# Attention scores as row-tiled K=64 matmuls: dense kT in place of block-diagonal kblk, two units scored per step, head order and semaphore counts adjusted

A Trainium2 kernel in raw Bass, reviewed for correctness before it was run.

## The reference

~~~python
import numpy as np
import jax
import jax.numpy as jnp
def _softmax(x, axis=-1):
    return jax.nn.softmax(x, axis=axis)
def _gelu(x):
    return jax.nn.gelu(x, approximate=True)
def _silu(x):
    return jax.nn.silu(x)
def _sigmoid(x):
    return jax.nn.sigmoid(x)
def _layernorm(x, axis=-1, eps=1e-05):
    m = jnp.mean(x, axis=axis, keepdims=True)
    v = jnp.var(x, axis=axis, keepdims=True)
    return (x - m) / jnp.sqrt(v + eps)
def _scatter_add(tgt, idx, src, axis=0):
    return tgt.at[idx].add(src)
def _segment_sum(src, seg, n):
    return jax.ops.segment_sum(src, seg, n)
kernel_name = 'mk_flamingo_gated_d1_seqx_r4_635fb9'
def setup_inputs(seed: int=0):
    np.random.seed(seed)
    _w = jnp.asarray
    def _rec_inputs():
        import jax
        import jax.numpy as jnp
        _rk = jax.random.key(seed)
        x = -0.0002928 + 1 * jax.random.normal(jax.random.fold_in(_rk, 1), (32, 128, 512), jnp.float32)
        _lenS = 128 - jax.random.randint(jax.random.fold_in(_rk, 7), (32,), 0, max(1, 128 // 4) + 1, jnp.int32)
        _lenS2 = 128 - jax.random.randint(jax.random.fold_in(_rk, 8), (32,), 0, max(1, 128 // 4) + 1, jnp.int32)
        _ctx_512P = jax.random.normal(jax.random.fold_in(_rk, 11), (32, 16, 128), jnp.float32)
        _ctx_512c = jax.random.dirichlet(jax.random.fold_in(_rk, 511), 0.3 * jnp.ones((16,), jnp.float32), (32, 128))
        _ctx_512t = jnp.einsum('bsk,bkd->bsd', _ctx_512c, _ctx_512P)
        _ctx_512t = _ctx_512t * jax.lax.rsqrt(jnp.mean(jnp.square(_ctx_512t)) + 1e-12) * 0.953939
        ctx_512 = 0.000227908 + 0.99994 * (_ctx_512t + 0.3 * jax.random.normal(jax.random.fold_in(_rk, 611), (32, 128, 128), jnp.float32))
        _g = jax.random.normal(jax.random.fold_in(_rk, 9001), (2, 1), jnp.float32)
        _g = jnp.sign(_g) * jnp.maximum(jnp.abs(_g), 1.0) + (_g == 0) * 1.0
        g_xattn = _g[0]
        g_ffn = _g[1]
        return (x, ctx_512, g_xattn, g_ffn)
    x, ctx_512, g_xattn, g_ffn = _rec_inputs()
    def _L0_xattn_setup():
        import jax, jax.numpy as jnp
        import numpy as np
        B, S, L = (2, 256, 256)
        DIM_Q, H, K, D_C, D_CQ, R = (512, 16, 128, 128, 384, 64)
        def _rope_tables(seq_len, dim, dtype):
            inv_freq = 1.0 / 10000.0 ** (jnp.arange(0, dim, 2, dtype=dtype) / dim)
            t = jnp.arange(seq_len, dtype=dtype)
            freqs = t[:, None] * inv_freq[None, :]
            sin = jnp.repeat(jnp.sin(freqs), 2, axis=-1)
            cos = jnp.repeat(jnp.cos(freqs), 2, axis=-1)
            return (sin, cos)
        def _rotate_half(x):
            h = x.shape[-1] // 2
            return jnp.concatenate([-x[..., h:], x[..., :h]], axis=-1)
        key = jax.random.key(seed)
        ks = jax.random.split(key, 8)
        s_in = 1.0 / np.sqrt(DIM_Q)
        s_k = 1.0 / np.sqrt(K)
        s_cq = 1.0 / np.sqrt(D_CQ)
        s_c = 1.0 / np.sqrt(D_C)
        return {'hidden_q': jax.random.normal(ks[0], (B, S, DIM_Q), jnp.float32), 'kv_c': jax.random.normal(ks[1], (B, L, D_C), jnp.float32), 'Wq': jax.random.normal(ks[2], (H * K, DIM_Q), jnp.float32) * s_in, 'w_kc_q': jax.random.normal(ks[3], (H, K, D_CQ), jnp.float32) * s_k, 'w_kc_kv': jax.random.normal(ks[4], (H, K, D_C), jnp.float32) * s_k, 'W_qr': jax.random.normal(ks[5], (H, D_CQ, R), jnp.float32) * s_cq / np.sqrt(R), 'W_kr': jax.random.normal(ks[6], (H, D_C, R), jnp.float32) * s_c, 'Wo': jax.random.normal(ks[7], (DIM_Q, H * K), jnp.float32) * s_k}
    _L0_xattn_all = _L0_xattn_setup()
    _L0_xattn_in = {k: v for k, v in _L0_xattn_all.items() if k in ('Wq', 'w_kc_q', 'w_kc_kv', 'W_qr', 'W_kr', 'Wo')}
    del _L0_xattn_all
    def _L0_ffn_setup():
        import jax, jax.numpy as jnp
        import numpy as np
        B, S, D = (4, 1024, 512)
        E, K, I, J = (8, 2, 352, 1408)
        CAP_FACTOR = 1.25
        STD = 0.02
        def _moe_routed(x_flat, router, w_up_gate, w_down):
            T, d = x_flat.shape
            logits = jnp.einsum('td,de->te', x_flat, router)
            topk_logits, sel = jax.lax.top_k(logits, K)
            cw = jax.nn.softmax(topk_logits, axis=-1).astype(x_flat.dtype)
            C = int(np.ceil(T * K / E * CAP_FACTOR))
            e_flat = sel.reshape(-1)
            oh = jax.nn.one_hot(e_flat, E, dtype=jnp.int32)
            pos_all = jnp.cumsum(oh, axis=0) - oh
            pos = jnp.take_along_axis(pos_all, e_flat[:, None], axis=1)[:, 0]
            valid = pos < C
            safe_pos = jnp.where(valid, pos, C)
            tok = jnp.repeat(jnp.arange(T), K)
            buf = jnp.zeros((E, C, d), x_flat.dtype).at[e_flat, safe_pos].set(x_flat[tok], mode='drop')
            gate_up = jnp.einsum('ecd,edm->ecm', buf, w_up_gate)
            gate, up = jnp.split(gate_up, [I], axis=-1)
            h = jax.nn.silu(gate) * up
            out_buf = jnp.einsum('eci,eid->ecd', h, w_down)
            gathered = out_buf[e_flat, jnp.minimum(safe_pos, C - 1)]
            gathered = gathered * valid[:, None].astype(x_flat.dtype)
            w = cw.reshape(-1)
            y = jnp.zeros((T, d), x_flat.dtype).at[tok].add(w[:, None] * gathered)
            return y
        def _shared_mlp(x_flat, shared_w_up_gate, shared_w_down):
            gu = jnp.einsum('td,dm->tm', x_flat, shared_w_up_gate)
            gate, up = jnp.split(gu, [J], axis=-1)
            return jnp.einsum('tm,md->td', jax.nn.silu(gate) * up, shared_w_down)
        key = jax.random.key(seed)
        kx, kr, ku, kd, ksu, ksd = jax.random.split(key, 6)
        x = jax.random.normal(kx, (B, S, D), dtype=jnp.float32)
        router = STD * jax.random.truncated_normal(kr, -3, 3, (D, E), dtype=jnp.float32)
        w_up_gate = STD * jax.random.truncated_normal(ku, -3, 3, (E, D, 2 * I), dtype=jnp.float32)
        w_down = STD * jax.random.truncated_normal(kd, -3, 3, (E, I, D), dtype=jnp.float32)
        shared_w_up_gate = STD * jax.random.truncated_normal(ksu, -3, 3, (D, 2 * J), dtype=jnp.float32)
        shared_w_down = STD * jax.random.truncated_normal(ksd, -3, 3, (J, D), dtype=jnp.float32)
        return {'x': x, 'router': router, 'w_up_gate': w_up_gate, 'w_down': w_down, 'shared_w_up_gate': shared_w_up_gate, 'shared_w_down': shared_w_down}
    _L0_ffn_all = _L0_ffn_setup()
    _L0_ffn_in = {k: v for k, v in _L0_ffn_all.items() if k in ('router', 'w_up_gate', 'w_down', 'shared_w_up_gate', 'shared_w_down')}
    del _L0_ffn_all
    return {'x': x, 'ctx_512': ctx_512, 'g_xattn': g_xattn, 'g_ffn': g_ffn, 'L0_xattn_Wq': _L0_xattn_in['Wq'], 'L0_xattn_w_kc_q': _L0_xattn_in['w_kc_q'], 'L0_xattn_w_kc_kv': _L0_xattn_in['w_kc_kv'], 'L0_xattn_W_qr': _L0_xattn_in['W_qr'], 'L0_xattn_W_kr': _L0_xattn_in['W_kr'], 'L0_xattn_Wo': _L0_xattn_in['Wo'], 'L0_ffn_router': _L0_ffn_in['router'], 'L0_ffn_w_up_gate': _L0_ffn_in['w_up_gate'], 'L0_ffn_w_down': _L0_ffn_in['w_down'], 'L0_ffn_shared_w_up_gate': _L0_ffn_in['shared_w_up_gate'], 'L0_ffn_shared_w_down': _L0_ffn_in['shared_w_down']}
def reference(x, ctx_512, g_xattn, g_ffn, L0_xattn_Wq, L0_xattn_w_kc_q, L0_xattn_w_kc_kv, L0_xattn_W_qr, L0_xattn_W_kr, L0_xattn_Wo, L0_ffn_router, L0_ffn_w_up_gate, L0_ffn_w_down, L0_ffn_shared_w_up_gate, L0_ffn_shared_w_down):
    import jax
    import jax.numpy as jnp
    def _L0_xattn_ref(hidden_q, kv_c, Wq, w_kc_q, w_kc_kv, W_qr, W_kr, Wo):
        import jax, jax.numpy as jnp
        import numpy as np
        B, S, L = (2, 256, 256)
        DIM_Q, H, K, D_C, D_CQ, R = (512, 16, 128, 128, 384, 64)
        def _rope_tables(seq_len, dim, dtype):
            inv_freq = 1.0 / 10000.0 ** (jnp.arange(0, dim, 2, dtype=dtype) / dim)
            t = jnp.arange(seq_len, dtype=dtype)
            freqs = t[:, None] * inv_freq[None, :]
            sin = jnp.repeat(jnp.sin(freqs), 2, axis=-1)
            cos = jnp.repeat(jnp.cos(freqs), 2, axis=-1)
            return (sin, cos)
        def _rotate_half(x):
            h = x.shape[-1] // 2
            return jnp.concatenate([-x[..., h:], x[..., :h]], axis=-1)
        b, s, _ = hidden_q.shape
        l = kv_c.shape[1]
        q_hk = (hidden_q @ Wq.T).reshape(b, s, H, K)
        q_big = jnp.einsum('bshk,hkq->bshq', q_hk, w_kc_q)
        sin, cos = _rope_tables(l, D_C, kv_c.dtype)
        kv_rope = kv_c * cos[None] + _rotate_half(kv_c) * sin[None]
        q_r = jnp.einsum('bshq,hqr->bhsr', q_big, W_qr)
        k_r = jnp.einsum('bld,hdr->bhlr', kv_rope, W_kr)
        scores = jnp.einsum('bhsr,bhlr->bhsl', q_r, k_r)
        attn = jax.nn.softmax(scores, axis=-1)
        ctx_c = jnp.einsum('bhsl,bld->bhsd', attn, kv_rope)
        ctx_lat = jnp.einsum('bhsd,hkd->bshk', ctx_c, w_kc_kv)
        out = ctx_lat.reshape(b, s, H * K) @ Wo.T
        return out
    def _L0_ffn_ref(x, router, w_up_gate, w_down, shared_w_up_gate, shared_w_down):
        import jax, jax.numpy as jnp
        import numpy as np
        B, S, D = (4, 1024, 512)
        E, K, I, J = (8, 2, 352, 1408)
        CAP_FACTOR = 1.25
        STD = 0.02
        def _moe_routed(x_flat, router, w_up_gate, w_down):
            T, d = x_flat.shape
            logits = jnp.einsum('td,de->te', x_flat, router)
            topk_logits, sel = jax.lax.top_k(logits, K)
            cw = jax.nn.softmax(topk_logits, axis=-1).astype(x_flat.dtype)
            C = int(np.ceil(T * K / E * CAP_FACTOR))
            e_flat = sel.reshape(-1)
            oh = jax.nn.one_hot(e_flat, E, dtype=jnp.int32)
            pos_all = jnp.cumsum(oh, axis=0) - oh
            pos = jnp.take_along_axis(pos_all, e_flat[:, None], axis=1)[:, 0]
            valid = pos < C
            safe_pos = jnp.where(valid, pos, C)
            tok = jnp.repeat(jnp.arange(T), K)
            buf = jnp.zeros((E, C, d), x_flat.dtype).at[e_flat, safe_pos].set(x_flat[tok], mode='drop')
            gate_up = jnp.einsum('ecd,edm->ecm', buf, w_up_gate)
            gate, up = jnp.split(gate_up, [I], axis=-1)
            h = jax.nn.silu(gate) * up
            out_buf = jnp.einsum('eci,eid->ecd', h, w_down)
            gathered = out_buf[e_flat, jnp.minimum(safe_pos, C - 1)]
            gathered = gathered * valid[:, None].astype(x_flat.dtype)
            w = cw.reshape(-1)
            y = jnp.zeros((T, d), x_flat.dtype).at[tok].add(w[:, None] * gathered)
            return y
        def _shared_mlp(x_flat, shared_w_up_gate, shared_w_down):
            gu = jnp.einsum('td,dm->tm', x_flat, shared_w_up_gate)
            gate, up = jnp.split(gu, [J], axis=-1)
            return jnp.einsum('tm,md->td', jax.nn.silu(gate) * up, shared_w_down)
        b, s, d = x.shape
        x_flat = x.reshape(b * s, d)
        routed = _moe_routed(x_flat, router, w_up_gate, w_down)
        shared = _shared_mlp(x_flat, shared_w_up_gate, shared_w_down)
        return (routed + shared).reshape(b, s, d)
    x = x + jnp.tanh(g_xattn[0]) * _L0_xattn_ref(_layernorm(x, axis=-1), ctx_512, L0_xattn_Wq, L0_xattn_w_kc_q, L0_xattn_w_kc_kv, L0_xattn_W_qr, L0_xattn_W_kr, L0_xattn_Wo)
    x = x + jnp.tanh(g_ffn[0]) * _L0_ffn_ref(_layernorm(x, axis=-1), L0_ffn_router, L0_ffn_w_up_gate, L0_ffn_w_down, L0_ffn_shared_w_up_gate, L0_ffn_shared_w_down)
    return x
_drawn_inputs = setup_inputs
def setup_inputs(seed=0):
    import zlib
    import numpy as np
    out = dict(_drawn_inputs(seed))
    spreads = {}
    factors = {'L0_ffn_router': 4.12, 'L0_ffn_w_up_gate': 3.584, 'L0_ffn_w_down': 3.594}
    for name, (base, spread) in spreads.items():
        noise = np.random.default_rng([zlib.crc32(name.encode()), seed]).standard_normal(out[name].shape)
        drawn = base * np.exp(spread * noise) if base else spread * noise
        out[name] = jnp.asarray(drawn.astype(out[name].dtype))
    for name, factor in factors.items():
        out[name] = (out[name] * factor).astype(out[name].dtype)
    return out
~~~

## The kernel before

This version passed the check below.

Parts that the change does not touch are left out, as marked.

~~~python
from contextlib import ExitStack
import concourse.bass as bass
from concourse import mybir
F32 = mybir.dt.float32
BF16 = mybir.dt.bfloat16
I32 = mybir.dt.int32
ALU = mybir.AluOpType
ACT = mybir.ActivationFunctionType
AX = mybir.AxisListType
P = 128
NB = 32
S = 128
D = 512
KT = D // P
H = 16
R = 64
DQ = 384
NPAIR = H // 2
UPB = 4
NU = NB * UPB
NG = NB // 2
EPS = 1e-5
RSQRT_SEED = float(0x5F3759DF)
RSQRT_OPS = 17
E = 8
I = 352
CAP = 1280
J = 1408
JT = J // P
SLICE = KT * 2 * P + D
PIECE = SLICE // 2
IT = 3
IW = [P, P, I - 2 * P]
XW = KT * 2 * I + IT * D
XPIECE = XW // 4
TPX = CAP // P
NQ = E * TPX // 2
HI, LO = 0, 1
PASSES = ((HI, HI), (HI, LO), (LO, HI))
FIRST_STEP, LOOP_STEP, LOOPS, LAST_STEP = -24, 16, 5, 135
FFN_FIRST = 98
BODY = 16
def build(nc, x, kv_t, kv_n, gates, Wq, w_qk, W_qr, W_kr, w_kv, Wo_t, router, tables, ident, w_shared, w_expert,
          route_const, token_ids, out):
    ctx = ExitStack()
    with ctx:
        def sem(name):
            return ctx.enter_context(nc.semaphore(name))
        def bank(name):
            return ctx.enter_context(nc.psum_tensor(name, [P, 512], F32))
        ARENA = 52900
        arena = ctx.enter_context(nc.sbuf_tensor("arena", [P, ARENA], F32))
        taken = [0]
        def words(n):
            at = taken[0]
            taken[0] += n
            assert taken[0] <= ARENA, taken[0]
            return arena[:, at:at + n]
        def halves(region):
            return region.bitcast(BF16)
        ident_sb = words(P)
        table_sb = words(4 * P)
# ... lines 63 to 73 left out
        bm_at = taken[0]
        B_region = words(2 * KT * H * R // 2)
        B_w = halves(B_region).rearrange("p (l t n) -> p l t n", l=2, t=KT)
        M_region = words(2 * H * D // 2)
        M_w = halves(M_region).rearrange("p (l h n) -> p l h n", l=2, h=H)
        BM_region = arena[:, bm_at:taken[0]]
        k_region = words(2 * NPAIR * 512)
        work_at = taken[0]
        Kr_w = halves(words(H * R)).rearrange("p (l n) -> p l n", l=2)
        q_region = words(2 * NPAIR * 256)
        qT = [halves(q_region[:, g * 2048:(g + 1) * 2048]).rearrange("p (l m n) -> p l m n", l=2, m=NPAIR)
              for g in range(2)]
        kblk = [halves(k_region[:, g * 4096:(g + 1) * 4096]).rearrange("p (l m b n) -> p l m b n", l=2, m=NPAIR, b=2)
                for g in range(2)]
        xT1_region = words(2 * KT * 256)
        xT1 = [halves(xT1_region[:, g * 1024:(g + 1) * 1024]).rearrange("p (l t n) -> p l t n", l=2, t=KT)
               for g in range(2)]
        kvT_region = words(2 * 256)
        kvT = [halves(kvT_region[:, g * 256:(g + 1) * 256]).rearrange("p (l n) -> p l n", l=2) for g in range(2)]
        kvN_region = words(2 * 256)
        kvN = [halves(kvN_region[:, g * 256:(g + 1) * 256]).rearrange("p (l b n) -> p l b n", l=2, b=2)
               for g in range(2)]
        kvT_raw = words(512).rearrange("p (r n) -> p r n", r=2)
        kvN_raw = words(256).rearrange("p (b n) -> p b n", b=2)
        rope_a = words(256)
        rope_b = words(256)
# ... lines 100 to 102 left out
        pT_region = words(512)
        pT = halves(pT_region).rearrange("p (l n) -> p l n", l=2)
        cT_region = words(512)
        cT = halves(cT_region).rearrange("p (l h n) -> p l h n", l=2, h=4)
        neg_max = words(16).rearrange("p (u h) -> p u h", u=4)
        den = words(16).rearrange("p (u h) -> p u h", u=4)
# ... lines 109 to 114 left out
        xT32 = words(2 * D).rearrange("p (b n) -> p b n", b=2)
        xT2 = [halves(words(D)).rearrange("p (l t n) -> p l t n", l=2, t=KT) for _ in range(2)]
        stats = words(4 * 6).rearrange("p (c n) -> p c n", c=4)
        mean = words(4)
# ... lines 119 to 174 left out
        c_bank = bank("c_bank")
        o_bank = [bank("o0"), bank("o1")]
        p_bank = bank("p_bank")
        m_bank = bank("m_bank")
        ab_bank = [score_bank[0], score_bank[1], o_bank[0], o_bank[1]]
        def piece_bank(q):
            return score_bank[1] if q % 2 == 1 and q < 8 else p_bank
        acc_bank = [o_bank[0], o_bank[1], t_bank, c_bank]
        gate_bank = [score_bank[0], p_bank]
        up_bank = [score_bank[1], m_bank]
        xt_bank = [t_bank, c_bank]
        gu_bank = [score_bank[0], score_bank[1]]
        xd_bank = [o_bank[0], o_bank[1]]
        x1_d = nc.dram_tensor("x1_d", [NB, S, D], F32, kind="Internal").ap()
        xn2_d = nc.dram_tensor("xn2_d", [NB, S, D], F32, kind="Internal").ap()
        xT2_d = nc.dram_tensor("xT2_d", [NB, P, 2 * D], BF16, kind="Internal").ap()
        y_d = nc.dram_tensor("y_d", [8, S, D], F32, kind="Internal").ap()
        slot_token_d = nc.dram_tensor("slot_token_d", [E * CAP, 1], I32, kind="Internal").ap()
        xrow_d = nc.dram_tensor("xrow_d", [E * CAP, D], F32, kind="Internal").ap()
        const_in, table_in = sem("const_in"), sem("table_in")
        wa_in = [sem(f"wa_in{i}") for i in range(4)]
        wq_in = [sem(f"wq_in{i}") for i in range(4)]
        kr_in = sem("kr_in")
        wo_in = [sem(f"wo_in{i}") for i in range(4)]
        a_mm, a_hi, a_lo, b_mm, b_hi, b_lo = sem("a_mm"), sem("a_hi"), sem("a_lo"), sem("b_mm"), sem("b_hi"), sem("b_lo")
        kr_hi, kr_lo = sem("kr_hi"), sem("kr_lo")
        wq_hi, wq_lo = sem("wq_hi"), [sem("wq_lo_even"), sem("wq_lo_odd")]
        mf_hi, mf_lo = sem("mf_hi"), sem("mf_lo")
        m_mm, m_hi, m_lo = sem("m_mm"), sem("m_hi"), sem("m_lo")
        tanh_done, kblk_zero = sem("tanh_done"), sem("kblk_zero")
        xln_in, kvt_in, kvn_in = sem("xln_in"), sem("kvt_in"), sem("kvn_in")
        xres_in = [sem("xres_in0"), sem("xres_in1")]
        x1_out = [sem("x1_out0"), sem("x1_out1")]
        xn2_out = [sem("xn2_out0"), sem("xn2_out1")]
        xT2_out = [sem("xT2_out0"), sem("xT2_out1")]
        scored, maxed, exped, inverted, normed = (sem("scored"), sem("maxed"), sem("exped"), sem("inverted"),
                                                  sem("normed"))
        pt_mm, pt_hi, pt_lo = sem("pt_mm"), sem("pt_hi"), sem("pt_lo")
        ct_mm, ct_hi, ct_lo = sem("ct_mm"), sem("ct_hi"), sem("ct_lo")
        o_mm, x1_done = sem("o_mm"), sem("x1_done")
        pr_mm, pr_hi, pr_lo = sem("pr_mm"), sem("pr_hi"), sem("pr_lo")
        ln_mm = {"l1": sem("l1_mm"), "l2": sem("l2_mm")}
        ln_up = {"l1": sem("l1_up"), "l2": sem("l2_up")}
# ... lines 218 to 241 left out
        def wait(eng, s, c, per, it):
            if it is None:
                if c > 0:
                    eng.wait_ge(s, c)
            else:
                assert c > 0
                eng.wait_ge(s, it * per + c)
        def at(c, per, it):
            return c if it is None else it * per + c
        def run_steps(eng, step, last=LAST_STEP):
            for k in range(-12, LOOP_STEP):
                step(k, None)
            with eng.Fori(0, LOOPS) as it:
                for k in range(LOOP_STEP, LOOP_STEP + BODY):
                    step(k, it)
            for k in range(LOOP_STEP + BODY * LOOPS, last + 1):
                step(k, None)
        def within(i, n):
            return 0 <= i < n
        def run_shared(eng, step):
            for v in range(22, 33):
                step(v, None)
            with eng.Fori(0, 2) as it:
                for v in range(33, 55):
                    step(v, it)
            for v in range(77, 89):
                step(v, None)
        def run_experts(eng, step, first=-1):
            for k in range(first, 3):
                step(k, None)
            with eng.Fori(0, 3) as it:
                for k in range(3, 13):
# ... lines 274 to 284 left out
        def _(sp):
# ... lines 286 to 357 left out
            for c in range(4):
                heads = slice(4 * c, 4 * c + 4)
                sp.dma_start(Wq_sb[:, heads, :], Wq_h[:, heads, :]).then_inc(wq_in[c], 16)
            sp.dma_start(kr_stage, W_kr).then_inc(kr_in, 16)
# ... lines 362 to 364 left out
            sp.dma_start(router_sb.rearrange("p (t e) -> p t e", t=KT),
                         router.rearrange("(t p) e -> p t e", t=KT)).then_inc(const_in, 16)
            for h in range(4):
                load_m(h)
            for k in range(-21, -12):
                step(k, None)
            sp.wait_ge(zeroed, 2)
            sp.dma_start(slot_token_d.rearrange("(p c) o -> p (c o)", p=P), zero_ids).then_inc(ids_zero, 16)
            xT2_g = xT2_d.rearrange("(g b) p n -> g p b n", b=4)
            for h in range(4, 8):
                load_m(h)
            run_steps(sp, step, NU - 2)
            sp.wait_ge(scored, NU)
            sp.dma_start(xs[0], xT2_g[0]).then_inc(xs_in[0], 16)
            for k in range(NU - 1, LAST_STEP + 1):
                step(k, None)
            x1_t = x1_d.rearrange("(g b) s d -> g s b d", b=4)
            y_t = y_d.rearrange("(g b) s d -> g s b d", b=4)
            attention_over(sp)
            sp.dma_start(xs[1], xT2_g[1]).then_inc(xs_in[1], 16)
            sp.dma_start(y_sb, x1_t[0]).then_inc(y_in, 16)
            for n in range(12, 2 * JT):
                load_wsh(n)
            sp.wait_ge(gu_mm, 11)
            sp.dma_start(xs[0], xT2_g[2]).then_inc(xs_in[0], 16)
# ... lines 390 to 424 left out
            def shared_step(v, it):
                g, m = v // JT, v % JT
                if v in (28, 32):
                    sp.wait_ge(y_out, 16 * (12 if v == 28 else 16))
                    sp.dma_start(y_sb, y_t[1] if v == 28 else x1_t[2]).then_inc(y_in, 16)
                if 24 <= v < 32:
                    t = v - 24
# ... lines 432 to 450 left out
        def _(pe):
            def step(k, it):
                m = k % 8
                u = k
                if within(u, NU):
                    b, hg = u // 4, u % 4
                    wait(pe, ct_lo, u + 1, 16, it)
                    if hg == 0:
                        wait(pe, x1_done, b - 1, 4, it)
                        if u == 0:
                            pe.wait_ge(m_lo, H)
                    n = 0
                    for h in range(4):
                        for a, w in PASSES:
                            mm = pe.matmul(o_bank[b % 2][:, :], lhsT=cT[:, a, h, :], rhs=M_w[:, w, 4 * hg + h, :],
                                           start=(hg == 0 and n == 0), stop=(hg == 3 and n == 11))
                            n += 1
                    if hg == 3:
                        mm.then_inc(o_mm, 1)
                u = k + 1
                if within(u, NU):
                    g, b = u // 8, u // 4
                    wait(pe, pt_lo, u + 1, 16, it)
                    wait(pe, ct_lo, u, 16, it)
                    if u % 8 == 0:
                        wait(pe, ropeN_step, 6 * (g + 1), 12, it)
                    for n, (a, w) in enumerate(PASSES):
                        mm = pe.matmul(c_bank[:, :], lhsT=kvN[g % 2][:, a, b % 2, :], rhs=pT[:, w, :],
                                       start=(n == 0), stop=(n == 2))
                    mm.then_inc(ct_mm, 1)
                u = k + 2
                if within(u, NU):
                    wait(pe, normed, u + 1, 16, it)
                    wait(pe, pt_lo, u, 16, it)
                    for h in range(4):
                        mm = pe.transpose(t_bank[:, h * S:(h + 1) * S], prob[:, u % 4, h, :], ident_sb)
                    mm.then_inc(pt_mm, 1)
                u = k + 4
                if within(u, NU):
                    g, b, hg = u // 8, u // 4, u % 4
                    wait(pe, exped, u - 1, 16, it)
                    wait(pe, pr_lo, 8 * g + 2 * hg + 2, 16, it)
                    for pr in range(2):
                        mp = 2 * hg + pr
                        for n, (a, w) in enumerate(PASSES):
                            mm = pe.matmul(score_bank[u % 2][:, pr * 256:(pr + 1) * 256],
                                           lhsT=qT[g % 2][:, a, mp, (b % 2) * S:(b % 2 + 1) * S],
                                           rhs=kblk[g % 2][:, w, mp, b % 2, :], start=(n == 0), stop=(n == 2))
                    mm.then_inc(scored, 1)
                q = k + 12
                if within(q, 8 * NG):
                    g, j = q // 8, q % 8
                    wait(pe, pr_lo, q if q >= 8 else q - 1, 16, it)
                    if q in (0, 1):
                        pe.wait_ge(b_lo, 4 + 4 * q)
                    if q == 1:
                        pe.wait_ge(kr_lo, 1)
                    if j == 0:
                        wait(pe, ln_lo["l1"], 2 * (g + 1), 4, it)
                    if j == 1:
                        wait(pe, ropeT_step, 5 * (g + 1), 10, it)
                    for half in range(2):
                        mp = 2 * (j // 2) + half
                        cols = slice(mp * P, (mp + 1) * P)
                        o = piece_bank(q)[:, half * 256:(half + 1) * 256]
                        if j % 2 == 0:
                            for n in range(3 * KT):
                                t, (a, w) = n // 3, PASSES[n % 3]
                                mm = pe.matmul(o, lhsT=B_w[:, a, t, cols], rhs=xT1[g % 2][:, w, t, :],
                                               start=(n == 0), stop=(n == 3 * KT - 1))
                        else:
                            for n, (a, w) in enumerate(PASSES):
                                mm = pe.matmul(o, lhsT=Kr_w[:, a, cols], rhs=kvT[g % 2][:, w, :],
                                               start=(n == 0), stop=(n == 2))
                    mm.then_inc(pr_mm, 1)
# ... lines 526 to 529 left out
            def misc_free(t1, b, bl, it):
                for s, c, top in ((ln_lo["l1"], t1, NB), (ln_up["l2"], b, NB), (lg_up, bl, NB)):
                    wait(pe, s, min(c, top) if it is None else c, 4, it)
            def misc(k, it):
                m = k % 8
# ... lines 535 to 547 left out
                if m in (6, 7):
                    b = 2 * (c - 1) + m - 6
                    if within(b, NB):
# ... lines 551 to 555 left out
                        mm.then_inc(lg_mm, 1)
            def ln_transposes(rows, done):
                for t in range(KT):
                    mm = pe.transpose(m_bank[:, t * P:(t + 1) * P], rows[:, t * P:(t + 1) * P], ident_sb)
# ... lines 560 to 581 left out
            for n in range(8):
# ... lines 583 to 590 left out
                for h in range(8):
                    for i, (a, w) in enumerate(PASSES):
                        mm = pe.matmul(ab_bank[(n + 2) % 4][:, h * R:(h + 1) * R],
                                       lhsT=Wq_w[half][:, a, h, t * P:(t + 1) * P], rhs=A_w[:, w, 8 * half + h, :],
                                       start=(i == 0), stop=(i == 2))
                mm.then_inc(b_mm, 1)
            pe.wait_ge(const_in, 64)
            def gate_up(v, it, parts=(0, 1)):
# ... lines 599 to 715 left out
        def _(act):
            def step(k, it):
                m = k % 8
                u = k + 1
                if within(u, NU):
                    wait(act, ct_mm, u + 1, 16, it)
                    act.copy(cT[:, HI].rearrange("p h n -> p (h n)"), c_bank[:, :]).then_inc(ct_hi, 1)
                u = k + 2
                if within(u, NU):
                    wait(act, pt_mm, u + 1, 16, it)
                    act.copy(pT[:, HI, :], t_bank[:, :]).then_inc(pt_hi, 1)
                if k % 2 == 1:
                    upper_piece(k + 12, it)
                u = k + 4
                if within(u, NU):
                    wait(act, maxed, u + 1, 16, it)
                    for h in range(4):
                        mm = act.activation(prob[:, u % 4, h, :], score_bank[u % 2][:, h * S:(h + 1) * S], ACT.Exp,
                                            bias=neg_max[:, u % 4, h:h + 1], accum_out=den[:, u % 4, h:h + 1])
                    mm.then_inc(exped, 1)
                if k % 2 == 0:
                    upper_piece(k + 12, it)
                if -12 <= k < -4:
                    for h in (2 * (k + 12), 2 * (k + 12) + 1):
                        act.wait_ge(m_mm, h + 1)
                        act.copy(M_w[:, HI, h, :], o_bank[h % 2][:, :]).then_inc(m_hi, 1)
                    for h in (2 * (k + 12) + 4, 2 * (k + 12) + 5):
                        if h < H:
                            upper_mf(h)
                c = k // 8
                if m in (2, 3):
                    t1 = 2 * (c + 2) + m - 2
                    if within(t1, NB):
                        g = t1 // 2
                        wait(act, ln_mm["l1"], t1 + 1, 4, it)
                        act.copy(xT1[g % 2][:, HI, :, (t1 % 2) * S:(t1 % 2 + 1) * S],
                                 m_bank[:, :].rearrange("p (t n) -> p t n", t=KT)).then_inc(ln_up["l1"], 1)
                if m in (4, 5):
                    b = 2 * (c - 1) + m - 4
                    if within(b, NB):
                        wait(act, ln_mm["l2"], b + 1, 4, it)
                        wait(act, ln_lo["l2"], b - 1, 4, it)
                        wait(act, xT2_out[b % 2], 16 * (b // 2), 32, it)
                        act.copy(xT32[:, b % 2, :], m_bank[:, :])
                        act.copy(xT2[b % 2][:, HI].rearrange("p t n -> p (t n)"),
                                 m_bank[:, :]).then_inc(ln_up["l2"], 1)
                if m in (6, 7):
                    b = 2 * (c - 1) + m - 6
                    if within(b, NB):
                        wait(act, lg_mm, b + 1, 4, it)
                        act.copy(logits[:, b, :] if it is None else logits[:, bass.ds(at(b, 4, it), 1), :],
                                 m_bank[:, 0:E] if it is None else
                                 m_bank[:, 0:E].rearrange("p (o e) -> p o e", o=1)).then_inc(lg_up, 1)
                if it is None and within(k - FFN_FIRST, 12):
                    split_wsh(k - FFN_FIRST)
            def upper_mf(h):
                act.wait_ge(wo_in[h % 4], 32 * (h // 4 + 1))
                wait(act, m_mm, h - 3, 0, None)
                act.copy(mf_w[:, h % 4, HI, :], mf_ring[:, h % 4, :]).then_inc(mf_hi, 1)
            def upper_piece(q, it):
                if within(q, 8 * NG):
                    wait(act, pr_mm, q + 1, 16, it)
                    g, j = q // 8, q % 8
                    jp = slice(2 * (j // 2), 2 * (j // 2) + 2)
                    src = piece_bank(q)
                    if j % 2 == 0:
                        act.copy(qT[g % 2][:, HI, jp, :],
                                 src[:, :].rearrange("p (m n) -> p m n", m=2)).then_inc(pr_hi, 1)
                    else:
                        if q in (1, 9):
                            act.wait_ge(kblk_zero, 1 + q // 9)
                        for s in range(2):
                            i = act.copy(kblk[g % 2][s * R:(s + 1) * R, HI, jp, :, s * S:(s + 1) * S],
                                         src[s * R:(s + 1) * R, :].rearrange("p (m b n) -> p m b n", m=2, b=2))
                        i.then_inc(pr_hi, 1)
            def split_wsh(n):
                act.wait_ge(wsh_in[n % 3], 16 * (n // 3 + 1))
                act.copy(wsh[n // 2][:, HI, (n % 2) * PIECE:(n % 2 + 1) * PIECE], wsh_raw[:, n % 3, :])\
                    .then_inc(wsh_hi, 1)
            def split_wx(n, it):
                e, r = n // 4, n % 4
                wait(act, wx_in[n % 2], 16 * (n // 2 + 1), 64, it)
                if r == 0:
                    wait(act, xd_mm, 10 * (e - 1), 20, it)
                act.copy(wx[e % 2][:, HI, r * XPIECE:(r + 1) * XPIECE], wx_raw[:, n % 2, :]).then_inc(wx_hi, 1)
            def upper_a(half):
                act.wait_ge(a_mm, half + 1)
                act.copy(A_w[:, HI, 8 * half:8 * half + 8, :].rearrange("p h r -> p (h r)"),
                         ab_bank[half][:, :]).then_inc(a_hi, 1)
            def upper_wq(h):
                if h % 4 == 0:
                    act.wait_ge(wq_in[h // 4], 16)
                act.copy(Wq_w[h // 8][:, HI, h % 8, :], Wq_sb[:, h, :]).then_inc(wq_hi, 1)
            def upper_b(n):
                act.wait_ge(b_mm, n + 1)
                act.copy(B_w[:, HI, n % KT, (n // KT) * 512:(n // KT + 1) * 512],
                         ab_bank[(n + 2) % 4][:, :]).then_inc(b_hi, 1)
            upper_a(0)
# ... lines 814 to 824 left out
            act.wait_ge(kr_in, 16)
            act.copy(Kr_w[:, HI, :], kr_stage).then_inc(kr_hi, 1)
            act.wait_ge(const_in, 64)
            act.activation(tanh_sb, gate_sb, ACT.Tanh).then_inc(tanh_done, 1)
            for n in range(4, 8):
                upper_b(n)
# ... lines 831 to 839 left out
            for v in range(1, 22):
                if v == 4:
                    act.wait_ge(ranked, 1)
                    act.copy(rt_rank, gate_bank[0][:, 0:N8])
                    act.copy(rt_count, gate_bank[0][:, N8:2 * N8]).then_inc(rank_up, 1)
                if v > 1:
                    silu_step(v, None)
# ... lines 847 to 874 left out
            def row_out(n1, it):
                wait(act, xd_mm, n1 + 1, 20, it)
                wait(act, xo_out[n1 % 4], 16 * (n1 // 4), 80, it)
                act.copy(xo[:, n1 % 4, :], xd_bank[n1 % 2][:, :]).then_inc(xo_up, 1)
            expert_step(-1, None)
            silu_step(22, None)
# ... lines 881 to 886 left out
        def _(dve):
            def lower(dst, src, hi):
                return dve.tensor_tensor(dst, src, hi, ALU.subtract)
            def step(k, it):
# ... lines 891 to 897 left out
                u = k + 3
                if within(u, NU):
                    wait(dve, exped, u + 1, 16, it)
                    dve.reciprocal(rden[:, u % 4, :], den[:, u % 4, :]).then_inc(inverted, 1)
                links(*((1, 2) if m == 0 else (10, 11)))
                if k % 4 == 3 and within(k // 4, NB):
                    b = k // 4
                    wait(dve, o_mm, b + 1, 4, it)
                    wait(dve, xres_in[b % 2], 16 * (b // 2 + 1), 32, it)
                    if b == 0:
                        dve.wait_ge(tanh_done, 1)
                    dve.scalar_tensor_tensor(out=x1[:, b % 2, :], in0=o_bank[b % 2][:, :], scalar=tanh_sb[:, 0:1],
                                             in1=x1[:, b % 2, :], op0=ALU.mult, op1=ALU.add).then_inc(x1_done, 1)
                u = k + 1
                if within(u, NU):
                    wait(dve, ct_hi, u + 1, 16, it)
                    lower(cT[:, LO].rearrange("p h n -> p (h n)"), c_bank[:, :],
                          cT[:, HI].rearrange("p h n -> p (h n)")).then_inc(ct_lo, 1)
                links(*((3, 4) if m == 0 else (12, 13)))
                u = k + 2
                if within(u, NU):
                    wait(dve, pt_hi, u + 1, 16, it)
                    lower(pT[:, LO, :], t_bank[:, :], pT[:, HI, :]).then_inc(pt_lo, 1)
                links(*((5,) if m == 0 else (14,)))
                u = k + 4
                if within(u, NU):
                    wait(dve, scored, u + 1, 16, it)
                    dve.tensor_reduce(neg_max[:, u % 4, :], score_bank[u % 2][:, :].rearrange("p (h n) -> p h n", h=4),
                                      AX.X, ALU.max, negate=True).then_inc(maxed, 1)
                links(*((6, 7) if m == 0 else (15, 16)))
                q = k + 12
                if within(q, 8 * NG):
                    wait(dve, pr_hi, q + 1, 16, it)
                    g, j = q // 8, q % 8
                    jp = slice(2 * (j // 2), 2 * (j // 2) + 2)
                    src = piece_bank(q)
                    if j % 2 == 0:
                        lower(qT[g % 2][:, LO, jp, :], src[:, :].rearrange("p (m n) -> p m n", m=2),
                              qT[g % 2][:, HI, jp, :]).then_inc(pr_lo, 1)
                    else:
                        for s in range(2):
                            rows, cols = slice(s * R, (s + 1) * R), slice(s * S, (s + 1) * S)
                            i = lower(kblk[g % 2][rows, LO, jp, :, cols],
                                      src[rows, :].rearrange("p (m b n) -> p m b n", m=2, b=2),
                                      kblk[g % 2][rows, HI, jp, :, cols])
                        i.then_inc(pr_lo, 1)
                if m in (2, 3):
                    t1 = 2 * (c + 2) + m - 2
                    if within(t1, NB):
                        wait(dve, ln_up["l1"], t1 + 1, 4, it)
                        dst = xT1[(t1 // 2) % 2][:, :, :, (t1 % 2) * S:(t1 % 2 + 1) * S]
                        lower(dst[:, LO], m_bank[:, :].rearrange("p (t n) -> p t n", t=KT),
                              dst[:, HI]).then_inc(ln_lo["l1"], 1)
                links(*((8, 9) if m == 0 else (17,)))
                if m == 1:
                    norms(g2, g1, it)
                if -12 <= k < -4:
                    for h in (2 * (k + 12), 2 * (k + 12) + 1):
                        dve.wait_ge(m_hi, h + 1)
                        lower(M_w[:, LO, h, :], o_bank[h % 2][:, :], M_w[:, HI, h, :]).then_inc(m_lo, 1)
                if k % 4 == 3 and within(k // 4, NB):
                    b = k // 4
# ... lines 960 to 966 left out
            def rsqrt_link(i, g2, g1, it):
                has2, has1 = within(g2, NG), within(g1, NG)
                cols = slice(0 if has2 else 2, 4 if has1 else 2)
                v, y, n = var_eps[:, cols], rstd[:, cols], newton[:, cols]
                m_e, m_o, q_e, q_o = (stats[:, cols, f] for f in (1, 4, 2, 5))
                mu, dif = mean[:, cols], mean_dif[:, cols]
                if i == 1:
# ... lines 974 to 1026 left out
            def lower_b(n):
                dve.wait_ge(b_hi, n + 1)
                cols = slice((n // KT) * 512, (n // KT + 1) * 512)
                lower(B_w[:, LO, n % KT, cols], ab_bank[(n + 2) % 4][:, :], B_w[:, HI, n % KT, cols]).then_inc(b_lo, 1)
            for k in range(FIRST_STEP, -14):
                step(k, None)
# ... lines 1033 to 1041 left out
            dve.wait_ge(kr_hi, 1)
            lower(Kr_w[:, LO, :], kr_stage, Kr_w[:, HI, :]).then_inc(kr_lo, 1)
            for n in range(4, 8):
                lower_b(n)
            run_steps(dve, step)
            def hidden(v, it):
# ... lines 1048 to 1051 left out
                wait(dve, h_hi, v + 1, 22, it)
                lower(hsh[v % 2][:, LO, :], h32[v % 2], hsh[v % 2][:, HI, :]).then_inc(h_lo, 1)
            def add_shared(g, it):
                if g < 7:
                    wait(dve, acc_mm, g + 1, 2, it)
                wait(dve, y_in, 16 * (g + 1 if it is None and g < 2 else g + 3), 32, it)
                for t in range(4):
                    if g == 7:
# ... lines 1060 to 1131 left out
            def lower_wsh(n):
                dve.wait_ge(wsh_hi, n + 1)
                cols = slice((n % 2) * PIECE, (n % 2 + 1) * PIECE)
                lower(wsh[n // 2][:, LO, cols], wsh_raw[:, n % 3, :], wsh[n // 2][:, HI, cols]).then_inc(wsh_lo, 1)
            attention_over(dve)
            lower_wsh(12)
# ... lines 1138 to 1153 left out
            def expert_step(k, it):
                for j in range(IT):
                    if within(k, NQ):
# ... lines 1157 to 1159 left out
                        dve.tensor_tensor(h32[n1 % 2][rows, 0:256], silu[n1 % 2][rows, 0:256],
                                          gu_bank[n1 % 2][rows, 256:512], ALU.mult).then_inc(xmul, 1)
                        wait(dve, xmul, n1 + 1, 30, it)
                        dve.tensor_copy(hx[k % 2][rows, HI, j, :], h32[n1 % 2][rows, 0:256]).then_inc(xhh, 1)
                        wait(dve, xhh, n1 + 1, 30, it)
                        lower(hx[k % 2][rows, LO, j, :], h32[n1 % 2][rows, 0:256],
                              hx[k % 2][rows, HI, j, :]).then_inc(xhl, 1)
                    if j == 0 and within(k + 1, NQ):
                        q = k + 1
# ... lines 1169 to 1190 left out
            run_shared(dve, shared_step)
        @block.gpsimd
        def _(pool):
            tab = table_sb.rearrange("p (i n) -> p i n", i=4)
            def both(t):
                return tab[:, t, :].unsqueeze(1).broadcast_to([P, 2, P])
            def step(k, it):
                m = k % 8
                c = k // 8
                if -12 <= k < -6:
                    lower_mf(2 * (k + 12) + 4)
                    lower_mf(2 * (k + 12) + 5)
                if k == -6:
                    pool.wait_ge(b_mm, 4)
                    pool.memset(k_region[:, 4096:8192], 0.0).then_inc(kblk_zero, 1)
                u = k + 3
                if within(u, NU):
                    wait(pool, inverted, u + 1, 16, it)
                    pool.tensor_tensor(prob[:, u % 4], prob[:, u % 4],
                                       rden[:, u % 4, :].unsqueeze(2).broadcast_to([P, 4, S]),
                                       ALU.mult).then_inc(normed, 1)
                if m in (4, 5):
                    b = 2 * (c - 1) + m - 4
                    if within(b, NB):
                        wait(pool, ln_up["l2"], b + 1, 4, it)
                        pool.tensor_tensor(xT2[b % 2][:, LO].rearrange("p t n -> p (t n)"), xT32[:, b % 2, :],
                                           xT2[b % 2][:, HI].rearrange("p t n -> p (t n)"),
                                           ALU.subtract).then_inc(ln_lo["l2"], 1)
# ... lines 1219 to 1234 left out
                if m == 4 and within((k + 4) // 8, NG):
# ... lines 1236 to 1250 left out
                    link(pool.tensor_tensor(a, a, b, ALU.add), 5)
                    link(pool.tensor_tensor(kvN[g % 2][:, LO], a, kvN[g % 2][:, HI], ALU.subtract), 6)
                if it is None and within(k - FFN_FIRST, 12):
                    lower_wsh(k - FFN_FIRST)
            def lower_mf(h):
                pool.wait_ge(mf_hi, h + 1)
                pool.tensor_tensor(mf_w[:, h % 4, LO, :], mf_ring[:, h % 4, :], mf_w[:, h % 4, HI, :],
                                   ALU.subtract).then_inc(mf_lo, 1)
            def lower_wsh(n):
                pool.wait_ge(wsh_hi, n + 1)
                cols = slice((n % 2) * PIECE, (n % 2 + 1) * PIECE)
                pool.tensor_tensor(wsh[n // 2][:, LO, cols], wsh_raw[:, n % 3, :], wsh[n // 2][:, HI, cols],
                                   ALU.subtract).then_inc(wsh_lo, 1)
            pool.memset(zero_ids, 0).then_inc(zeroed, 1)
            pool.memset(one, 1.0).then_inc(zeroed, 1)
            pool.memset(k_region[:, 0:4096], 0.0).then_inc(kblk_zero, 1)
            pool.wait_ge(zeroed, 2)
            pool.wait_ge(table_in, 32)
            for k in range(FIRST_STEP, -12):
                step(k, None)
            for h in range(1, H, 2):
                pool.wait_ge(wq_hi, h + 1)
                pool.tensor_tensor(Wq_w[h // 8][:, LO, h % 8, :], Wq_sb[:, h, :], Wq_w[h // 8][:, HI, h % 8, :],
                                   ALU.subtract).then_inc(wq_lo[1], 1)
            for h in range(4):
                lower_mf(h)
            pool.wait_ge(const_in, 64)
            run_steps(pool, step)
# ... lines 1279 to 1291 left out
            def lower_wx(n, it):
                e, cols = n // 4, slice((n % 4) * XPIECE, (n % 4 + 1) * XPIECE)
                wait(pool, wx_hi, n + 1, 8, it)
                pool.tensor_tensor(wx[e % 2][:, LO, cols], wx_raw[:, n % 2, :], wx[e % 2][:, HI, cols],
# ... lines 1296 to 1319 left out
            def gather_rows(s, it):
# ... lines 1321 to 1323 left out
                pool.tensor_copy(weight_now.rearrange("p (b c) -> p b c", c=2), src(weight_of))
                pool.tensor_copy(slot_now.rearrange("p (b c) -> p b c", c=2), src(slot_of)).then_inc(now_done, 1)
                wait_first(now_done, s + 1, 2, it, 14 + s % 2)
                for i in range(8):
# ... lines 1328 to 1343 left out
def kernel(**inputs):
# ... lines 1345 to 1383 left out
    args = [nc.dram_tensor(k, a.shape, mybir.dt.from_np(a.dtype), kind="ExternalInput").ap()
            for k, a in arrays.items()]
    out = nc.dram_tensor("result", (NB, S, D), F32, kind="ExternalOutput").ap()
# ... lines 1387 to 1390 left out
~~~

## The change

The change drops the zero-padded block-diagonal key buffer and stores the projected keys densely as `kT`, in the same layout as `qT`. Each head's scores then come from a 64-row matmul. The two heads of a pair sit in partitions 0–63 and 64–127, so they use different row groups of the PE array and write different PSUM banks. One even step now scores two units at once, with `score_bank[0]` holding even heads and `score_bank[1]` odd heads, and `head_of` maps each unit to its rows of `M_w`. The zeroing memsets, the `kblk_zero` semaphore and the split key copies go away.

~~~diff
--- before.py
+++ after.py
@@ -82,10 +82,10 @@
         Kr_w = halves(words(H * R)).rearrange("p (l n) -> p l n", l=2)
         q_region = words(2 * NPAIR * 256)
         qT = [halves(q_region[:, g * 2048:(g + 1) * 2048]).rearrange("p (l m n) -> p l m n", l=2, m=NPAIR)
               for g in range(2)]
-        kblk = [halves(k_region[:, g * 4096:(g + 1) * 4096]).rearrange("p (l m b n) -> p l m b n", l=2, m=NPAIR, b=2)
-                for g in range(2)]
+        kT = [halves(k_region[:, g * 2048:(g + 1) * 2048]).rearrange("p (l m n) -> p l m n", l=2, m=NPAIR)
+              for g in range(2)]
         xT1_region = words(2 * KT * 256)
         xT1 = [halves(xT1_region[:, g * 1024:(g + 1) * 1024]).rearrange("p (l t n) -> p l t n", l=2, t=KT)
                for g in range(2)]
         kvT_region = words(2 * 256)
@@ -200,9 +200,9 @@
         kr_hi, kr_lo = sem("kr_hi"), sem("kr_lo")
         wq_hi, wq_lo = sem("wq_hi"), [sem("wq_lo_even"), sem("wq_lo_odd")]
         mf_hi, mf_lo = sem("mf_hi"), sem("mf_lo")
         m_mm, m_hi, m_lo = sem("m_mm"), sem("m_hi"), sem("m_lo")
-        tanh_done, kblk_zero = sem("tanh_done"), sem("kblk_zero")
+        tanh_done = sem("tanh_done")
         xln_in, kvt_in, kvn_in = sem("xln_in"), sem("kvt_in"), sem("kvn_in")
         xres_in = [sem("xres_in0"), sem("xres_in1")]
         x1_out = [sem("x1_out0"), sem("x1_out1")]
         xn2_out = [sem("xn2_out0"), sem("xn2_out1")]
@@ -257,8 +257,10 @@
             for k in range(LOOP_STEP + BODY * LOOPS, last + 1):
                 step(k, None)
         def within(i, n):
             return 0 <= i < n
+        def head_of(hg, h):
+            return 8 * (hg // 2) + 2 * h + hg % 2
         def run_shared(eng, step):
             for v in range(22, 33):
                 step(v, None)
             with eng.Fori(0, 2) as it:
@@ -373,9 +375,9 @@
             xT2_g = xT2_d.rearrange("(g b) p n -> g p b n", b=4)
             for h in range(4, 8):
                 load_m(h)
             run_steps(sp, step, NU - 2)
-            sp.wait_ge(scored, NU)
+            sp.wait_ge(scored, NU // 2)
             sp.dma_start(xs[0], xT2_g[0]).then_inc(xs_in[0], 16)
             for k in range(NU - 1, LAST_STEP + 1):
                 step(k, None)
             x1_t = x1_d.rearrange("(g b) s d -> g s b d", b=4)
@@ -461,9 +463,9 @@
                             pe.wait_ge(m_lo, H)
                     n = 0
                     for h in range(4):
                         for a, w in PASSES:
-                            mm = pe.matmul(o_bank[b % 2][:, :], lhsT=cT[:, a, h, :], rhs=M_w[:, w, 4 * hg + h, :],
+                            mm = pe.matmul(o_bank[b % 2][:, :], lhsT=cT[:, a, h, :], rhs=M_w[:, w, head_of(hg, h), :],
                                            start=(hg == 0 and n == 0), stop=(hg == 3 and n == 11))
                             n += 1
                     if hg == 3:
                         mm.then_inc(o_mm, 1)
@@ -485,18 +487,20 @@
                     for h in range(4):
                         mm = pe.transpose(t_bank[:, h * S:(h + 1) * S], prob[:, u % 4, h, :], ident_sb)
                     mm.then_inc(pt_mm, 1)
                 u = k + 4
-                if within(u, NU):
+                if within(u, NU) and u % 2 == 0:
                     g, b, hg = u // 8, u // 4, u % 4
-                    wait(pe, exped, u - 1, 16, it)
-                    wait(pe, pr_lo, 8 * g + 2 * hg + 2, 16, it)
-                    for pr in range(2):
-                        mp = 2 * hg + pr
+                    wait(pe, exped, u, 16, it)
+                    wait(pe, pr_lo, 8 * g + 2 * hg + 4, 16, it)
+                    cols = slice((b % 2) * S, (b % 2 + 1) * S)
+                    for i in range(4):
+                        mp = 2 * hg + i
                         for n, (a, w) in enumerate(PASSES):
-                            mm = pe.matmul(score_bank[u % 2][:, pr * 256:(pr + 1) * 256],
-                                           lhsT=qT[g % 2][:, a, mp, (b % 2) * S:(b % 2 + 1) * S],
-                                           rhs=kblk[g % 2][:, w, mp, b % 2, :], start=(n == 0), stop=(n == 2))
+                            for s in range(2):
+                                rows = slice(s * R, (s + 1) * R)
+                                mm = pe.matmul(score_bank[s][:, i * S:(i + 1) * S], lhsT=qT[g % 2][rows, a, mp, cols],
+                                               rhs=kT[g % 2][rows, w, mp, cols], start=(n == 0), stop=(n == 2))
                     mm.then_inc(scored, 1)
                 q = k + 12
                 if within(q, 8 * NG):
                     g, j = q // 8, q % 8
@@ -776,19 +780,13 @@
                 if within(q, 8 * NG):
                     wait(act, pr_mm, q + 1, 16, it)
                     g, j = q // 8, q % 8
                     jp = slice(2 * (j // 2), 2 * (j // 2) + 2)
-                    src = piece_bank(q)
-                    if j % 2 == 0:
-                        act.copy(qT[g % 2][:, HI, jp, :],
-                                 src[:, :].rearrange("p (m n) -> p m n", m=2)).then_inc(pr_hi, 1)
-                    else:
-                        if q in (1, 9):
-                            act.wait_ge(kblk_zero, 1 + q // 9)
-                        for s in range(2):
-                            i = act.copy(kblk[g % 2][s * R:(s + 1) * R, HI, jp, :, s * S:(s + 1) * S],
-                                         src[s * R:(s + 1) * R, :].rearrange("p (m b n) -> p m b n", m=2, b=2))
-                        i.then_inc(pr_hi, 1)
+                    dst = (qT, kT)[j % 2][g % 2]
+                    if q == 9:
+                        act.wait_ge(b_mm, 4)
+                    act.copy(dst[:, HI, jp, :],
+                             piece_bank(q)[:, :].rearrange("p (m n) -> p m n", m=2)).then_inc(pr_hi, 1)
             def split_wsh(n):
                 act.wait_ge(wsh_in[n % 3], 16 * (n // 3 + 1))
                 act.copy(wsh[n // 2][:, HI, (n % 2) * PIECE:(n % 2 + 1) * PIECE], wsh_raw[:, n % 3, :])\
                     .then_inc(wsh_hi, 1)
@@ -920,28 +918,20 @@
                     lower(pT[:, LO, :], t_bank[:, :], pT[:, HI, :]).then_inc(pt_lo, 1)
                 links(*((5,) if m == 0 else (14,)))
                 u = k + 4
                 if within(u, NU):
-                    wait(dve, scored, u + 1, 16, it)
+                    wait(dve, scored, u // 2 + 1, 8, it)
                     dve.tensor_reduce(neg_max[:, u % 4, :], score_bank[u % 2][:, :].rearrange("p (h n) -> p h n", h=4),
                                       AX.X, ALU.max, negate=True).then_inc(maxed, 1)
                 links(*((6, 7) if m == 0 else (15, 16)))
                 q = k + 12
                 if within(q, 8 * NG):
                     wait(dve, pr_hi, q + 1, 16, it)
                     g, j = q // 8, q % 8
                     jp = slice(2 * (j // 2), 2 * (j // 2) + 2)
-                    src = piece_bank(q)
-                    if j % 2 == 0:
-                        lower(qT[g % 2][:, LO, jp, :], src[:, :].rearrange("p (m n) -> p m n", m=2),
-                              qT[g % 2][:, HI, jp, :]).then_inc(pr_lo, 1)
-                    else:
-                        for s in range(2):
-                            rows, cols = slice(s * R, (s + 1) * R), slice(s * S, (s + 1) * S)
-                            i = lower(kblk[g % 2][rows, LO, jp, :, cols],
-                                      src[rows, :].rearrange("p (m b n) -> p m b n", m=2, b=2),
-                                      kblk[g % 2][rows, HI, jp, :, cols])
-                        i.then_inc(pr_lo, 1)
+                    dst = (qT, kT)[j % 2][g % 2]
+                    lower(dst[:, LO, jp, :], piece_bank(q)[:, :].rearrange("p (m n) -> p m n", m=2),
+                          dst[:, HI, jp, :]).then_inc(pr_lo, 1)
                 if m in (2, 3):
                     t1 = 2 * (c + 2) + m - 2
                     if within(t1, NB):
                         wait(dve, ln_up["l1"], t1 + 1, 4, it)
@@ -1199,11 +1189,8 @@
                 c = k // 8
                 if -12 <= k < -6:
                     lower_mf(2 * (k + 12) + 4)
                     lower_mf(2 * (k + 12) + 5)
-                if k == -6:
-                    pool.wait_ge(b_mm, 4)
-                    pool.memset(k_region[:, 4096:8192], 0.0).then_inc(kblk_zero, 1)
                 u = k + 3
                 if within(u, NU):
                     wait(pool, inverted, u + 1, 16, it)
                     pool.tensor_tensor(prob[:, u % 4], prob[:, u % 4],
@@ -1262,9 +1249,8 @@
                 pool.tensor_tensor(wsh[n // 2][:, LO, cols], wsh_raw[:, n % 3, :], wsh[n // 2][:, HI, cols],
                                    ALU.subtract).then_inc(wsh_lo, 1)
             pool.memset(zero_ids, 0).then_inc(zeroed, 1)
             pool.memset(one, 1.0).then_inc(zeroed, 1)
-            pool.memset(k_region[:, 0:4096], 0.0).then_inc(kblk_zero, 1)
             pool.wait_ge(zeroed, 2)
             pool.wait_ge(table_in, 32)
             for k in range(FIRST_STEP, -12):
                 step(k, None)
~~~

## The check

The check is the build for the chip, then a run in the instruction-level simulator with its race detector on. The run must end, and the outputs must be finite and agree with the reference within bounds. The ways it can end:

A. it passes
B. a data race: two accesses to the same memory (SBUF, PSUM or DRAM) that nothing orders, a PSUM bank conflict among them
C. a semaphore race: a wait that different increments can meet, or an increment or clear that is not ordered with a wait and can change what the wait sees
D. deadlock or hang: instructions wait on each other for ever, whether the build finds the cycle, the simulator stops, or the run times out
E. NaN or inf turns up in an output or on the way
F. wrong values: finite, but they differ from the reference by more than the check allows
G. a read of memory that was never written or still holds another tile's data, or an access out of bounds
H. the build refuses the kernel: no space, an operand or instruction that the hardware rules do not allow, or a check of the builder such as low-precision accumulation
I. the chip stops the program with an error

## The review, before the run

**Head mapping (safe).** For hg in {0, 2}, `mp = 2 * hg + i` gives pairs 0–3 or 4–7. Bank s, column block i therefore holds head 2·mp + s = 4·hg + 2i + s. `head_of(hg, h)` gives 0,2,4,6 / 1,3,5,7 / 8,10,12,14 / 9,11,13,15 for hg = 0..3, which agrees.

**Layout of kT (safe).** A piece puts 128 rows (two heads × 64) by 256 tokens per pair into the bank. `kT[:, l, m, n]` takes that unchanged, and `cols` picks the batch half for both operands.

**Row tiles (safe as far as shown).** The operands of one matmul start at the same partition, 0 or 64. The Trainium skill's PSUM page forbids two row tiles in one bank at once; here s selects the bank. Within a bank, group i finishes before group i+1 starts, so a start flag costs only written bits, not data. The single increment on the last matmul is sound because matmuls complete in order.

**Arena (safe).** `kT` fills `k_region[:, 0:4096]`. The old code zeroed that range at the start with no wait and relied on the zeros, so nothing is staged there. The `b_mm` wait at q == 9 is conservative.

**Counts.** `scored` now rises 64 times in all, 8 per 16-step body. DVE waits `u // 2 + 1` with per = 8, and SP waits `NU // 2`; both match. Piece waits are 8g+4 for pairs 0–3 and 8g+8 for pairs 4–7, which is what those pairs need. `qT` and `kT` are double-buffered by group, and odd units are now scored earlier than before, so overwrites have more slack.

**Steady-state score banks (safe).** Units u and u+1 overwrite what u−2 and u−1 left. `wait(pe, exped, u, 16, it)` covers units 0..u−1, and exp follows the max through `maxed`. ACT's step k−1 needs only PE work up to step k−1, so there is no cycle.

**Start-up use of `score_bank[1]` (least trusted).** `piece_bank(q)` still returns `score_bank[1] if q % 2 == 1 and q < 8`, so pieces 1, 3, 5 and 7 use it.

- Piece 7 is issued at k = −5. It waits `pr_lo` ≥ 6 (`q if q >= 8 else q - 1`), and then ACT and DVE read the bank to make the HI and LO halves of `kT` for pairs 6 and 7.
- At k = −4, u = 0 scores into both banks. `wait(pe, exped, 0, ...)` emits nothing because c is 0. The other wait is `8 * g + 2 * hg + 4` = 4, already met by piece 7's own wait.
- The wait that would cover piece 7 is piece 8's `pr_lo` ≥ 8, but that code sits below the score block in the same step.

In the old code, u = 0 wrote only `score_bank[0]`. `score_bank[1]` was first scored at k = −3, behind piece 8's wait. Moving unit 1 forward by one step passes that wait.

Other PE waits around k = −5 do not appear to help. The layer-norm transpose for t1 = 3 needs `ln_lo["l1"]` ≥ 3, which DVE reaches at k = −6. The M products for h = 14 and 15 reuse `o_bank`, freed by `m_lo` up to 14, also DVE's k = −6. DVE lowers piece 7 only at k = −5. Some of those lines are hidden, but the buffers need nothing later.

So the PE write of `score_bank[1]` is unordered against ACT's `act.copy(dst[:, HI, jp, :], ...)` and DVE's `lower(dst[:, LO, jp, :], ...)` for q = 7. It is the same bank and the same partitions. If the write landed early, the keys of pairs 6 and 7 in group 0 would also be wrong.

**Numerics.** The removed products were with zeros, so accuracy is unchanged.

**Residual doubts.** A hidden wait on the old `scored` total would hang, and the builder might refuse operands at partition 64. Neither is indicated.

A 5%, B 84%, C 1%, D 2%, E 1%, F 2%, G 1%, H 3%, I 1%

Forecast: B

## The result

The version failed with a data race.

~~~text
PsumBankConflict: PSUM bank conflict (core 0): PE WRITE(score1) and the earlier Activation READ(score1) both use PSUM bank 1, partitions 0-31, and nothing orders them: the earlier instruction is Activation instruction #69 and engine PE is only synchronized with Activation instructions through #68. Two engines may not access one 2048-byte PSUM bank within the same 32-partition quadrant at the same time, reads included and whether or not their bytes overlap (here partitions 0-127 on Activation and 0-127 on PE): the bank is one single-ported RAM per partition and the hardware does not arbitrate. On trn2 the NEFF runs to completion and NRT reports TRAINIUM_NC_ERROR_TYPE_PSUM_COLLISION (NRT_EXEC_COMPLETED_WITH_ERR, code 1004), a colliding read can return corrupted data and a colliding Activation or DVE write is mostly dropped; measured for every pairing of a PE write, an Activation read or write and a DVE read or write in one block, clean across quadrants and across banks. Order the two with a semaphore wait, or put them on different banks. (neuron-cc's scheduler fences such pairs, in a pass concourse does not run; Tile serializes the accesses to each PSUM bank.)
Prior Instruction I-10247 : ACT TensorCopy wait:S[pr_mm]>=8 out=[dt.bfloat16@arena_set+29146:[[105800, 128], [1, 512]]] in=[dt.float32@score1_set:[[512, 128], [1, 512]]]  update:S[pr_hi]++1
Current Instruction I-1495 :  PE Matmult out=[dt.float32@score1_set:[[512, 128], [1, 128]]] in=[dt.bfloat16@arena_set+6798810:[[105800, 64], [1, 128]], dt.bfloat16@arena_set+6817242:[[105800, 64], [1, 128]]] start_tensor_calc=True stop_tensor_calc=False tile_size=(64, 128) tile_position=(64, 0) 
~~~

## The repair

A later version passed the same check. Against the failing version:

~~~diff
--- before.py
+++ after.py
@@ -485,19 +485,19 @@
                     wait(pe, normed, u + 1, 16, it)
                     wait(pe, pt_lo, u, 16, it)
                     for h in range(4):
                         mm = pe.transpose(t_bank[:, h * S:(h + 1) * S], prob[:, u % 4, h, :], ident_sb)
                     mm.then_inc(pt_mm, 1)
                 u = k + 4
                 if within(u, NU) and u % 2 == 0:
                     g, b, hg = u // 8, u // 4, u % 4
                     wait(pe, exped, u, 16, it)
-                    wait(pe, pr_lo, 8 * g + 2 * hg + 4, 16, it)
+                    wait(pe, pr_lo, 8 if u == 0 else 8 * g + 2 * hg + 4, 16, it)
                     cols = slice((b % 2) * S, (b % 2 + 1) * S)
                     for i in range(4):
                         mp = 2 * hg + i
                         for n, (a, w) in enumerate(PASSES):
                             for s in range(2):
                                 rows = slice(s * R, (s + 1) * R)
                                 mm = pe.matmul(score_bank[s][:, i * S:(i + 1) * S], lhsT=qT[g % 2][rows, a, mp, cols],
                                                rhs=kT[g % 2][rows, w, mp, cols], start=(n == 0), stop=(n == 2))
                     mm.then_inc(scored, 1)
~~~

## Why

**The fault.** At start-up, `score_bank[1]` serves more than one purpose. `return score_bank[1] if q % 2 == 1 and q < 8 else p_bank` puts projection pieces 1, 3, 5 and 7 there. The score block now writes both banks in one even step, through `score_bank[s][:, i * S:(i + 1) * S]` with s = 0 and 1. Its piece wait, `wait(pe, pr_lo, 8 * g + 2 * hg + 4, 16, it)`, counts the pieces whose `qT` and `kT` rows the matmuls read. It does not count the last reader of the bank being written.

**Order of events.**

- Piece q is issued by PE at k = q − 12, so piece 7 comes at k = −5. Being below 8, it waits only for `pr_lo` ≥ 6. ACT then reads the bank for the HI half (`wait(act, pr_mm, q + 1, 16, it)`, that is 8), and DVE reads it for the LO half.
- Unit 0 is scored at k = −4. `wait(pe, exped, u, 16, it)` has c = 0 and emits nothing. The piece wait asks for 0 + 0 + 4 = 4, which piece 7's wait for 6 already guarantees.
- The next wait that would cover piece 7 is piece 8's `pr_lo` ≥ 8. It belongs to the same step, but the code places it below the score block.

The message matches. The prior instruction is an ACT copy out of score1 with `wait:S[pr_mm]>=8`, which is piece 7. The current one is a PE matmul into score1 at `tile_position=(64, 0)` with `start_tensor_calc=True`, which is s = 1 and n = 0.

PE is synchronized with ACT through #68, one short of that copy. In the printed ACT code, the instruction just before piece 7's copy is the layer-norm copy for t1 = 2 at k = −6. `misc_free` includes a wait on `ln_lo["l1"]` that would cover that copy when its `t1` is 3. Its callers are left out above, so this last link is an inference.

The earlier version was ordered by placement. Unit 0 wrote only `score_bank[0]`. `score_bank[1]` was first scored by unit 1 at k = −3, after piece 8's wait at k = −4. Scoring units 0 and 1 together moved that write ahead of the wait.

**The repair.** The single changed line makes the wait `8 if u == 0 else 8 * g + 2 * hg + 4`. `pr_lo` reaches 8 only after DVE has lowered piece 7. DVE does that only after `wait(dve, pr_hi, q + 1, 16, it)`, so ACT's read is finished too. One wait therefore orders the write after both readers, which is a cure rather than a silenced check.

Only u = 0 needs it: u = 2 already asks for 0 + 4 + 4 = 8, and pieces from 8 on use `p_bank`. The step lies in the unrolled prologue, so the loop is unaffected. It adds no cycle, because PE issues piece 7 one step earlier. PE had to wait for the same value later in the same step for piece 8 anyway.

**Not settled.** The tool named only the ACT read. That the DVE read was equally unordered follows from the printed code, with some PE lines left out. What values the failing version would have produced was not run.

## On a chip

Yes, a run on a chip could go wrong if the accesses overlap: the Trainium skill's PSUM page reports measured `PSUM_COLLISION` errors and corrupted reads when PE writes a bank and quadrant that ACT or DVE is reading. By the code, a write that lands before the copies finish could also put score values into the group-0 keys of pairs 6 and 7. How often the timing would actually overlap was not run.

## The review in hindsight

The review was right, and named the pair of instructions that the tool reported. The deciding step was to treat the bank as a resource separate from the operands: `piece_bank(q)` "still returns" `score_bank[1]` for pieces 1, 3, 5 and 7. The review then put numbers into both waits of unit 0: `exped` at 0 emits nothing, and `pr_lo` at 4 is already met.

Placing piece 8's wait below the score block within the same step showed why the old order held and the new one did not. The argument that other PE waits give no cover rests partly on lines left out above. The review said so, and the tool's "only synchronized with Activation instructions through #68" agrees with it.

## What to carry to other kernels

When work is moved to an earlier step or two units are merged into one, list every bank the merged step writes and find the last access to it, read or write, by each other engine, including start-up users that borrow the bank only once. A wait that counts ready operands does not by itself show that the output bank is free. Evaluate the waits for the first unit with real numbers, since a count of zero may emit nothing and a wait lower in the same step does not protect what stands above it.
